# A change to a kernel

A Trainium2 kernel in raw Bass for eight cores. Each change is traced through the code before it is run; then its result is given, and at the end why.

## The inputs

From the reference program:

~~~python
kernel_name = 'mk_decoder_postln_d1_seqx_r4_c0ace6'
~~~

The reference program's inputs, by name, type and shape, before any split over the cores:

~~~text
x: float32 [4, 512, 256]
ctx_512: float32 [4, 1024, 128]
L0_attn_Wq: float32 [256, 1024]
L0_attn_Wk: float32 [256, 1024]
L0_attn_Wv: float32 [256, 1024]
L0_attn_Wo: float32 [1024, 256]
L0_attn_bo: float32 [256]
L0_xattn_Wk: float32 [256, 256]
L0_xattn_bk: float32 [256]
L0_xattn_Wq: float32 [256, 256]
L0_xattn_bq: float32 [256]
L0_xattn_Wv: float32 [256, 256]
L0_xattn_bv: float32 [256]
L0_xattn_Wck: float32 [128, 256]
L0_xattn_bck: float32 [256]
L0_xattn_Wcq: float32 [256, 256]
L0_xattn_bcq: float32 [256]
L0_xattn_Wcv: float32 [128, 256]
L0_xattn_bcv: float32 [256]
L0_xattn_Wp: float32 [256, 256]
L0_xattn_bp: float32 [256]
L0_ffn_w1: float32 [1024, 256]
L0_ffn_conv_w: float32 [1024, 1, 3]
L0_ffn_conv_b: float32 [1024]
L0_ffn_w2: float32 [256, 1024]
~~~

## The kernel

This version passes the check below. Parts that the changes do not touch are left out, as marked.

~~~python
from contextlib import ExitStack
import concourse.bass as bass
import numpy as np
from concourse import mybir
ALU = mybir.AluOpType
ACT = mybir.ActivationFunctionType
AX = mybir.AxisListType
F32 = mybir.dt.float32
F32R = mybir.dt.float32r
BF16 = mybir.dt.bfloat16
F16 = mybir.dt.float16
CORES = 8
P = 128
B, S, D = 4, 512, 256
CTX, CD = 1024, 128
H = 16
TT = S // P
KT = D // P
# ... lines 19 to 43 left out
BOTH = 2
# ... lines 45 to 50 left out
QUAD = 4
# ... lines 52 to 58 left out
def owners(units, who):
    count, out = {}, []
    for n in range(units):
        w = who(n)
        count[w] = count.get(w, 0) + 1
        out.append((w, count[w]))
    return out
def wide_blocks(u):
    return [(j, qt, c + (qt - j) * P) for j, c in WIDE_UNITS[u] for qt in range(j, TT)]
# ... lines 68 to 77 left out
def second_steps():
    steps = []
    for q in range(QUADS):
# ... lines 81 to 86 left out
        for near, p, u in order:
            steps.append(Step(len(steps), near, p, u))
# ... lines 89 to 91 left out
for _q in range(QUADS):
    _pairs = (2 * _q, 2 * _q + 1)
    GROUPS2 += [(False, (p,)) for p in _pairs] if _q in SINGLE_QUADS else [(False, _pairs)]
    GROUPS2.append((True, _pairs))
FIRST = [min(s.t for s in STEPS if s.near == near and s.pair in pairs) for near, pairs in GROUPS2]
GROUP_OF = {(near, p): g for g, (near, pairs) in enumerate(GROUPS2) for p in pairs}
LAST_OF, LAST_IN_SET, FIRST_IN_SET = {}, {}, {}
for _s in STEPS:
    LAST_OF[_s.near, _s.pair] = _s.t
    LAST_IN_SET[_s.set] = _s.t
    FIRST_IN_SET.setdefault(_s.set, _s.t)
TICKS = len(STEPS) + LAG
SLOT_ORDER = [(near, p) for near, pairs in GROUPS2 for p in pairs]
CLEARED = {one: n + 1 for n, one in enumerate(one for one in SLOT_ORDER if one[1] >= RING2)}
# ... lines 106 to 112 stand in the diff
    near, pairs = GROUPS2[g]
    if near:
        return ([("near_b", g, p, ab) for p in pairs for ab in range(BOTH)] + [("near_a", g, ab) for ab in range(BOTH)]
                + [("halo", g, 0)])
    return ([("cross", g, p, ab, tile, half) for p in pairs for tile in range(2) for half in range(2) for ab in range(BOTH)]
            + [("halo", g, half) for half in range(2)])
HALO_ITEM = 2 * QUAD
def turn_items(g):
    pairs = GROUPS2[g][1]
    first, many = BOTH * (pairs[0] % 2), BOTH * len(pairs)
    tiles = [[QUAD * tile + n for n in range(first, first + many)] for tile in range(2)]
    return ([tiles[0] + tiles[1]] if len(pairs) == 1 else tiles) + [[HALO_ITEM]]
def side_schedule():
    at = {}
    def put(t, unit):
        at.setdefault(t, []).append(unit)
    units = []
    for g in range(len(GROUPS2)):
        turn = FIRST[g] - TURN_AHEAD
        turns = [("turn", g, part) for part in range(len(turn_items(g)))]
# ... lines 133 to 136 left out
        for n, unit in enumerate(turns):
            put(turn + n, unit)
        units += [(unit, turn - TURN_LAG) for unit in group_units(g)]
# ... lines 140 to 148 left out
    for n, unit in enumerate(LATE_UNITS):
        put(quiet + n, unit)
    for quad in range(QUADS):
        for near in (False, True):
            c, half = divmod(quad, 2)
            t = LAST_IN_SET[2 * quad + int(near)] + LAG + 3
            if c > 0:
                t = max(t, FINISH_EARLY[near] + 3)
            put(t, ("join", near, c, half))
            if half == 1:
                FINISH.setdefault(FINISH_EARLY[near] if c == 0 else TICKS + int(near), []).append((near, c))
    order = [unit for t in sorted(at) for unit in at[t]]
    return order, at
# ... lines 162 to 168 stand in the diff
KEPT_AT = {unit: n + 1 for n, unit in enumerate(BY_ACT_SIDE)}
SIDE_TICKS = max(max(SIDE_AT), TICKS + 1) + 1
SIDE_OWN = owners(len(SIDE), lambda n: "act" if SIDE[n] in KEPT_AT else "dve")
def last_turn(g):
    return ("turn", g, len(turn_items(g)) - 1)
def last_halo(g):
# ... lines 175 to 187 stand in the diff
    out, turn = [], 0
# ... lines 189 to 194 stand in the diff
    return out
BANK2 = banks2()
BEFORE2 = [max((m for m in range(n) if BANK2[m] == BANK2[n]), default=None) for n in range(len(UNITS2))]
WIDE_TURNS = {(6, 1): 0, (7, 1): 1, (10, 1): 2, (11, 1): 3, (14, 1): 4, (15, 1): 5}
STAGED = [unit for unit in UNITS2 if unit[0] in ("q", "k", "cq", "ck")]
COLS = {"q": 0, "k": 1, "cq": 2, "ck": 3}
def decoder_layer(nc, a, out):
    ctx = ExitStack()
    with ctx:
        def sb(name, shape, dt, scope=ctx):
            return scope.enter_context(nc.sbuf_tensor(name, shape, dt))
        def sem(name):
            return ctx.enter_context(nc.semaphore(name))
# ... lines 208 to 213 left out
        own_mask = sb("own_mask", [P, TT, MASKED], F32R)
        halo_mask = sb("halo_mask", [P, TT, P], F32R)
        own = sb("own", [P, TT, NQ], F32)
        join = sb("join", [P, 2, P], F32)
        halo_valid = sb("halo_valid", [P, 1], F32)
        eps = sb("eps", [P, 1], F32)
# ... lines 220 to 234 left out
        xs = sb("xs", [P, TT, D], F32)
        x1 = xs
        xt = sb("xt", [P, KT, S], F32)
# ... lines 238 to 242 left out
        ct = sb("ct", [P, CTX], F32, wroom)
# ... lines 244 to 248 left out
        x2 = sb("x2", [P, 3, D], F32)
        x1_own = x2
        stats = sb("stats", [P, TT, 6], F32)
        mv = sb("mv", [P, TT, 2], F32)
        sd = sb("sd", [P, TT], F32)
        rstd = sb("rstd", [P, TT], F32)
# ... lines 255 to 261 left out
        mx = sb("mx", [P, GRP, TT], F32)
        halo_q = sb("halo_q", [P, 2 * RING2, P], F32R)
        nmx = sb("nmx", [P, GRP, 2, TT], F32R)
        nm = sb("nm", [2 * TT, GRP, P], F32R)
        rec = sb("rec", [P, 2, TT], F32)
# ... lines 267 to 279 left out
        y1t = sb("y1t", [P, 8, S], F32, arena)
# ... lines 281 to 283 left out
        wx = {n: sb(n, [P, KT, D], F32, arena) for n in ("wxq", "wxk", "wxv", "wxcq", "wxp")}
        wx["wxck"] = sb("wxck", [P, D], F32, arena)
        wx["wxcv"] = sb("wxcv", [P, D], F32, arena)
# ... lines 287 to 312 left out
        v64 = sb("v64", [P, H, TT, 193], BF16, vroom)
        vroom.close()
        vroom = ExitStack()
        v16 = sb("v16", [P, H, TT, V2], F32, vroom)
        vc16 = sb("vc16", [P, H, CTX // P, V2], F32, vroom)
        vroom.close()
        v_held = sb("v_held", [P, H * TT * 193], BF16)
# ... lines 320 to 323 left out
        own_mask_in = sb("own_mask_in", [P, TT, MASKED], F32, sroom)
        halo_mask_in = sb("halo_mask_in", [P, TT, P], F32, sroom)
# ... lines 326 to 348 left out
        y1 = sb("y1", [P, TT, H * DH1], F32, yroom)
# ... lines 350 to 354 left out
        yt = sb("yt", [P, KT, NQ], F32, yroom)
        yt_halo = sb("yt_halo", [P, KT, P], F32, yroom)
        yroom.close()
        y_held = sb("y_held", [P, TT * H * DH1], F32)
        del y_held
        ps = ctx.enter_context(nc.psum_tensor("ps", [P, 4, BANK], F32))
        ps_s = ctx.enter_context(nc.psum_tensor("ps_s", [P, 2, BANK], F32))
        ps_o = ctx.enter_context(nc.psum_tensor("ps_o", [P, 2, BANK], F32))
        staged = {("ck", 0): st_ck0, ("ck", 1): st_ck1, ("k", 0): st_k0, ("k", 1): st_k1,
                  ("q", 0): st_q0, ("q", 1): st_q1, ("cq", 0): st_cq0, ("cq", 1): st_cq1}
# ... lines 365 to 370 stand in the diff
        p1, p1_act, p1_dve = sem("p1"), sem("p1_act"), sem("p1_dve")
        v_a, v_b, v_c = sem("v_high"), sem("v_mid"), sem("v_low")
        qk_hi, slots_ready, x_bo = sem("qk_high"), sem("slots_ready"), sem("x_plus_bo")
        loaded = [sem(f"wide_loaded{s}") for s in range(GRP)]
        second_loaded = [sem(f"wide_second_loaded{s}") for s in range(GRP)]
        max_rows = [sem(f"wide_max_rows{s}") for s in range(GRP)]
        row_ready, row_read = sem("wide_row_ready"), sem("wide_row_read")
        maxed, max_turned, max_kept = sem("wide_maxed"), sem("wide_max_turned"), sem("wide_max_kept")
        scored, exped = sem("wide_scored"), sem("wide_exped")
        split_v, split_p = sem("wide_split_by_vector"), sem("wide_split_by_pool")
        summed, stored = sem("wide_summed"), sem("wide_stored")
        own2 = [("act", BY_ACT2.index(unit) + 1) if unit in BY_ACT2 else ("dve", BY_DVE2.index(unit) + 1)
                for unit in UNITS2]
        y_turned, y1t_kept, halo_spread = sem("y1_turned_early"), sem("y1t_kept_early"), sem("halo_spread")
        p2, p2_act, p2_dve = sem("p2"), sem("p2_act"), sem("p2_dve")
        st_hi, st_lo = sem("stage_high"), sem("stage_low")
        ln_var, ln_sd = sem("ln_var"), sem("ln_sd")
        x1_done = sem("x1_done")
        slots_set, v_ones = sem("slots_set"), sem("v_ones")
        head_loaded = [[sem(f"{kind}_loaded{s}") for s in range(RING2)] for kind in ("cross", "near")]
        side_ready, side_read = sem("side_ready"), sem("side_read")
        own_maxed, side_kept = sem("own_maxed"), sem("side_kept")
        halo_set, rows_cleared = sem("halo_set"), sem("rows_cleared")
        own_scored, own_exped = sem("own_scored"), sem("own_exped")
        own_summed, sums_kept, y_done = sem("own_summed"), sem("sums_kept"), sem("y_done")
        N3 = 16
        own3 = owners(N3, lambda n: "act" if n in (2, 3, 4, 14) else "dve")
        p3, p3_act, p3_dve = sem("p3"), sem("p3_act"), sem("p3_dve")
        d1_done, xq_done, diag_done = sem("d1_done"), sem("xq_done"), sem("diag_done")
        mid, conved, silued, absed, largest_in = (sem(n) for n in ("mid_tap", "conved", "silued", "absed", "largest_in"))
        h_scaled, hq_done, out_done = sem("h_scaled"), sem("hq_done"), sem("out_done")
# ... lines 402 to 412 left out
        def unit_bank(n):
            b = BANK2[n]
            return ps[:, b, :] if b < 4 else first_side_bank(b - 4)
        def first_side_bank(b):
            return ps_s[:, b, :] if b < 2 else ps_o[:, 3 - b, :]
        def v_dst(m):
            t = vc16 if m < 4 else v16
            at = 2 * (m if m < 4 else m - 4)
            return t[:, :, at:at + 2, 0:DH2].rearrange("p h t d -> p t h d")
# ... lines 422 to 425 left out
        def stage_of(m):
            which, c, half = STAGED[m]
            first, width = (0, NQ) if which in ("q", "cq") else (half * S, S)
# ... lines 429 to 437 left out
        def staged_bank(m):
            return unit_bank(AT2[STAGED[m]])
# ... lines 440 to 442 left out
        def _(eng):
# ... lines 444 to 453 left out
            for n, name in enumerate(("L0_attn_bo", "L0_xattn_bp")):
                setup.append((rows[:, n, :], a[name].partition_broadcast(P)))
            for n, name in enumerate(("L0_xattn_bq", "L0_xattn_bk", "L0_xattn_bcq", "L0_xattn_bck", "L0_xattn_bv",
                                      "L0_xattn_bcv")):
                setup.append((cols[:, n, :], a[name].rearrange("(c p) -> p c", p=P)))
# ... lines 459 to 469 left out
            def max_row(s):
                to = qk2[WIDE_MAX_ROW:WIDE_MAX_ROW + 2, s, 1, :]
                eng.dma_start(to.bitcast(F32).rearrange("r (a n) -> r a n", a=TT), nm[:, s, :].bitcast(F32))\
# ... lines 473 to 482 left out
            for g in range(GROUPS):
                for i in range(GRP):
                    if g + 1 < GROUPS:
                        eng.wait_ge(scored, (g * GRP + i + 1) * WIDE_U)
                        eng.wait_ge(p1_dve, 8 + 2 * (2 * (g + 1) + i % 2 + 1))
                        load_qk(i, g + 1)
                    if g * GRP + i + 2 < H:
                        eng.wait_ge(max_kept, g * GRP + i + 3)
                        max_row((i + 2) % GRP)
                    if g + 1 < GROUPS:
                        load_second(i, g + 1)
                    if (g, i) == (GROUPS - 1, 0):
                        eng.dma_start(cs[:], a["ctx_512"].rearrange("a (t p) d -> p (a t) d", p=P)).then_inc(c_in, 16)
                    if (g, i) == (GROUPS - 1, 1):
# ... lines 497 to 503 stand in the diff
            def staged_until(which, c):
                eng.wait_ge(st_lo, max(m for m, unit in enumerate(STAGED) if unit[0:2] == (which, c)) + 1)
            def load_keys(near, p):
                c, first = divmod(BOTH * p * DH2, P)
                src, to = staged["k" if near else "ck", c][first:first + BOTH * DH2], keys_of(near, p)
                for rows, part in ((slice(0, MIXED), src), (slice(MIXED, STACK), src[:, 0, :])):
                    eng.dma_start(to[rows, :].bitcast(F32), part.bitcast(F32)).then_inc(head_loaded[near][p % RING2], 16)
            def load_q(near, p):
                for ab in range(BOTH):
                    c, first = divmod((BOTH * p + ab) * DH2, P)
                    src, to = staged["q" if near else "cq", c][first:first + DH2], qpad_of(near, p, ab)
# ... lines 515 to 520 left out
            staged_until("ck", 0)
            for p in range(RING2):
                load_keys(False, p)
            staged_until("cq", 0)
# ... lines 525 to 545 left out
        def _(eng):
# ... lines 547 to 550 left out
            def turn(bank, src, n=4):
# ... lines 552 to 568 left out
            def turn_max(n):
# ... lines 570 to 574 left out
                elif n - 4 < 2 * (8 - EARLY):
                    eng.wait_ge(p1_dve, 8 + 2 * EARLY + n - 3)
                elif sum(1 for head, _ in WIDE_TURNS if head + 1 < n):
                    eng.wait_ge(y1t_kept, sum(1 for head, _ in WIDE_TURNS if head + 1 < n))
                eng.transpose(ps[0:2 * TT, 3, 0:P], nmx[:, n % GRP, :, :].bitcast(F32).rearrange("p r t -> p (r t)"),
# ... lines 580 to 624 left out
            for n in range(10):
                free(own1, n, p1_act, p1_dve)
                bank = bank1(n)
                if n < 2:
                    eng.wait_ge(x_in, 16)
                    mm = turn(bank, lambda t: xs[:, t, n * P:(n + 1) * P])
                else:
# ... lines 632 to 635 left out
                    for kt in range(KT):
                        mm = eng.matmul(bank, xt[:, kt, t * P:(t + 1) * P], wv[:, kt, half * 512:half * 512 + 512],
# ... lines 638 to 655 left out
            def project(n, bank):
                c, which = divmod(n - 10, 2)
                w = wk if which else wq
                for kt in range(KT):
                    mm = eng.matmul(bank, w[:, kt, c * P:(c + 1) * P], xt[:, kt, :],
# ... lines 661 to 678 left out
            def between(n, u):
# ... lines 680 to 682 left out
                elif u == 1 and 2 <= n < 2 + 2 * (8 - EARLY):
                    eng.wait_ge(max_kept, n + 2)
                    project(N1 + n - 2, ps[:, 3, :])
                elif (n, u) in WIDE_TURNS:
# ... lines 687 to 689 left out
                    turn(ps[:, 3, :], lambda t: y1[:, t, c * P:(c + 1) * P]).then_inc(y_turned, 1)
# ... lines 691 to 706 left out
            def unit2(n):
                kind, *what = UNITS2[n]
                if BEFORE2[n] is not None:
                    who, count = own2[BEFORE2[n]]
                    eng.wait_ge(p2_act if who == "act" else p2_dve, count)
                product2(kind, what, unit_bank(n)).then_inc(p2, 1)
            def product2(kind, what, bank):
                if kind == "ct":
                    if what[0] == 0:
                        eng.wait_ge(row_read, H * WIDE_R)
                        eng.wait_ge(max_kept, H)
                        eng.wait_ge(y1t_kept, len(WIDE_TURNS))
                        eng.wait_ge(c_in, 16)
                    mm = turn(bank, lambda t: cs[:, 4 * what[0] + t, :])
                elif kind == "y":
                    eng.wait_ge(stored, H)
# ... lines 723 to 739 stand in the diff
                elif kind == "cv":
                    for t in range(2):
                        at = 2 * what[0] + t
                        mm = eng.matmul(bank[:, t * D:(t + 1) * D], ct[:, at * P:(at + 1) * P], wx["wxcv"][:, :],
                                        start=True, stop=True)
                elif kind == "xo":
                    if what[0] == 0:
                        eng.wait_ge(x1_done, 1)
                    for t in range(TT):
                        mm = eng.matmul(bank[:, 0:NQ], x1[:, t, what[0] * P:(what[0] + 1) * P], own[:, t, :],
                                        start=(t == 0), stop=(t == TT - 1))
# ... lines 751 to 756 stand in the diff
                        mm = eng.matmul(bank[:, 0:src.shape[1]], wx["wx" + kind][:, kt, what[0] * P:(what[0] + 1) * P], src,
                                        start=(kt == 0), stop=(kt == KT - 1))
                elif kind == "v":
                    for t in range(2):
                        at = 2 * (what[0] - 4) + t
                        for kt in range(KT):
                            mm = eng.matmul(bank[:, t * D:(t + 1) * D], xt[:, kt, at * P:(at + 1) * P],
                                            wx["wxv"][:, kt, :], start=(kt == 0), stop=(kt == KT - 1))
                elif what[0] == 0:
                    for x, (c0, c1) in enumerate(TILE_COLS):
# ... lines 767 to 773 left out
            def emptied(unit):
                who, count = own2[AT2[unit]]
                eng.wait_ge(p2_act if who == "act" else p2_dve, count)
            for n in range(AT2["v", 4]):
                unit2(n)
            def keys(j, n=P):
                return slice(j * P, j * P + n)
            def side(n):
                kind, *what = SIDE[n]
# ... lines 783 to 786 left out
                if SIDE[n] in LATE_UNITS:
                    product2(kind, what, bank).then_inc(side_ready, 1)
                    return
                if kind in ("turn", "join"):
                    if kind == "turn":
                        g, part = what
# ... lines 793 to 800 left out
                    else:
                        near, c, half = what
# ... lines 803 to 807 left out
                g = what[0]
# ... lines 809 to 818 left out
                if kind == "cross":
                    p, ab, tile, half = what[1:]
                    c0, c1 = TILE_COLS[tile]
                    head_in(p)
                    mm = eng.matmul(bank, qpad_of(near, p, ab)[:, c0:c1], keys_of(near, p)[:, keys(half * TT, S)],
                                    start=True, stop=True)
                elif kind == "near_b":
                    p, ab = what[1:]
# ... lines 827 to 831 left out
                elif kind == "near_a":
                    ab = what[1]
# ... lines 834 to 840 left out
                else:
                    half = what[1]
                    eng.wait_ge(halo_set, SLOT_ORDER.index((near, pairs[-1])) + 1)
                    for p in pairs:
                        mm = eng.matmul(bank, halo_q[:, RING2 * int(near) + p % RING2, :],
                                        keys_of(near, p)[:, keys(half * TT, S)], start=(p == pairs[0]),
# ... lines 847 to 882 left out
                    first = s.u == 0 and x == 0
                    last = s.u == (NEAR_UNITS if s.near else CROSS_UNITS) - 1 and x == len(s.pieces) - 1
                    mm = eng.matmul(ps_o[V2 * strip:V2 * strip + V2, 0, q0:q0 + w], v,
                                    probs[:, s.t % PRING, ab, c:c + w], start=first, stop=last, skip_group_check=True)
                mm.then_inc(own_summed, 1)
            def keep_awake(n, bank):
                for _ in range(n):
                    eng.matmul(bank, identb[:, :], w1t[:, 0, 0:BANK], start=True, stop=True)
            eng.wait_ge(slots_set, 2)
            eng.wait_ge(v_ones, 1)
# ... lines 893 to 912 stand in the diff
                    own_weigh(k - 1)
            for tick in range(TICKS, SIDE_TICKS):
                sides(tick)
            def project(n, c):
                for x in range(2 if n == 0 else 1):
                    lhs = yt_halo[:, c, :] if n else yt[:, c, TILE_COLS[x][0]:TILE_COLS[x][1]]
                    mm = eng.matmul(out_bank(n, x), lhs, wx["wxp"][:, c, :], start=(c == 0), stop=(c == KT - 1))
                return mm
            eng.wait_ge(own_exped, len(STEPS))
            eng.wait_ge(y_done, 2)
            for n in range(2):
                project(n, 0)
            keep_awake(9, ps_o[:, 0, :])
            for n in range(N3):
                keep_awake(AWAKE.get(n, 0), ps_o[:, 0, :])
# ... lines 928 to 933 left out
                elif n in (2, 14):
                    eng.wait_ge(diag_done, 1 if n == 2 else 2)
                    tiles = 3 if n == 2 else 2
                    mm = eng.matmul(bank[:, 0:tiles * P], ones[:, :], diag[:, 0:tiles, :], start=True, stop=True)
                elif n < 5:
# ... lines 939 to 942 left out
                elif n < 13:
# ... lines 944 to 948 left out
                elif n == 13:
                    eng.wait_ge(largest_in, HC)
                    mm = turn(bank, lambda t: hmax[:, t * P:(t + 1) * P], 2)
                else:
                    for part in range(2):
                        eng.wait_ge(hq_done, part + 1)
                        for t in range(2):
                            for c in range(4 * part, 4 * part + 4):
                                mm = eng.matmul(ps[:, 2 + t, 0:D], hq[:, c, t * P:(t + 1) * P], w2t[:, c, :],
                                                start=(c == 0), stop=(c == HC - 1))
                mm.then_inc(p3, 1)
            eng.wait_ge(p3_dve, 12)
        @block.scalar
# ... lines 962 to 970 stand in the diff
            def v_part(v, at, src, done):
                t, half = divmod(v, 2)
                eng.activation(v64[:, 8 * half:8 * half + 8, t, at:at + 64], src.rearrange("p (h d) -> p h d", d=64),
                               ACT.Copy).then_inc(done, 1)
            for v in range(9):
                if v < 8:
                    eng.wait_ge(p1, 3 + v)
                    v_part(v, 0, bank1(v + 2), v_a)
                if v:
                    eng.wait_ge(p1_dve, v)
# ... lines 981 to 998 left out
            for t in range(H * WIDE_U):
# ... lines 1000 to 1008 left out
                elif u == 1 and 2 <= n < 2 + 2 * (8 - EARLY):
                    qk_high(2 * EARLY + n - 2, ps[:, 3, :])
                elif (n, u) in WIDE_TURNS:
# ... lines 1012 to 1014 left out
            def stage_hi(m):
                which, c, half = STAGED[m]
                w = NQ if which in ("q", "cq") else S
                eng.wait_ge(p2, AT2[STAGED[m]] + 1)
                eng.activation(stage_of(m)[:, 0, :], staged_bank(m)[:, 0:w], ACT.Identity,
                               bias=cols[:, COLS[which], c:c + 1]).then_inc(st_hi, 1)
            def copy2(unit, dst, w):
                n = AT2[unit]
                eng.wait_ge(p2, n + 1)
                eng.activation(dst, unit_bank(n)[:, 0:w], ACT.Copy).then_inc(p2_act, 1)
# ... lines 1025 to 1034 stand in the diff
            for n in range(KT):
                copy2(("xt", n), xt[:, n, :], S)
            for m in range(5, len(STAGED)):
                stage_hi(m)
            def keep_sums(which):
                eng.wait_ge(own_summed, LAST_IN_SET[which] // UNIT_STEPS + 1)
                eng.activation(sums[:, which, :], ps_o[:, 0, 0:NQ], ACT.Copy).then_inc(sums_kept, 1)
            def keep_side(unit):
                eng.wait_ge(side_ready, SIDE_INDEX[unit] + 1)
                bank = side_bank(SIDE_INDEX[unit])
                if unit[0] == "turn":
# ... lines 1046 to 1048 left out
            def keep_turn(bank, g, part):
# ... lines 1050 to 1053 left out
                if items == [HALO_ITEM]:
                    at = BOTH * (pairs[0] % 2)
                    from_halo = bank[STACK:ROWS2, 0:4 * QUAD].rearrange("p (n x) -> p n x", x=4)
                    op = eng.activation(rows[:, :, P:P + 4], from_halo[:, at:at + many, :], ACT.Copy)
# ... lines 1058 to 1073 left out
            for t in range(SIDE_TICKS):
                if t < len(STEPS):
                    s = STEPS[t]
                    eng.wait_ge(own_scored, s.t + 1)
                    if s.t >= PRING:
                        eng.wait_ge(own_summed, (s.t - PRING) // UNIT_STEPS + 1)
                    w = s.width
                    eng.activation(probs[:, s.t % PRING, :, 0:w], score_bank(s)[:, :, 0:w], ACT.Exp, scale=SCALE2)\
                       .then_inc(own_exped, 1)
                if kept < 2 * QUADS and LAST_IN_SET[kept] + LAG + 1 == t:
                    keep_sums(kept)
                    kept += 1
                for unit in SIDE_AT.get(t, []):
# ... lines 1087 to 1093 stand in the diff
                return eng.activation(dst[:, P:P + 4], src[:, 2 * P:3 * P:32], ACT.Copy)
            eng.wait_ge(d1_done, 1)
            for t in range(3):
                op = eng.activation(diag[:, t, :], ident[:, :], ACT.Copy, scale=d1[:, t:t + 1])
            op.then_inc(diag_done, 1)
            eng.wait_ge(p3, 3)
            natural(tokscale[:, :], bank2(2)[:, 0:3 * P]).then_inc(p3_act, 1)
            for n in (3, 4):
                eng.wait_ge(p3, n + 1)
                natural(xqt[:, n - 3, :], bank2(n).bitcast(BF16)[:, 0:3 * P]).then_inc(p3_act, 1)
# ... lines 1104 to 1108 left out
                eng.wait_ge(silued, c + 1)
                if c > 1:
                    eng.wait_ge(largest_in, c - 1)
                eng.activation(habs[:, c % 2, :], ht[:, c, :], ACT.Abs).then_inc(absed, 1)
            for c in range(HC):
                eng.wait_ge(p3_dve, 3 + c)
                eng.activation(runs_of(conv[:, c % 2, :]), hpad[:, c % 3, :, 1:1 + P], ACT.Identity,
                               bias=convb[:, c:c + 1], scale=convw[:, c, 1:2]).then_inc(mid, 1)
                if c:
                    silu(c - 1)
# ... lines 1119 to 1125 stand in the diff
        def _(eng):
            eng.memset(eps[:, :], EPS)
            eng.memset(mx_half[:], 0.0)
            eng.memset(mx_parts[:].bitcast(F32), 0.0)
            eng.drain()
            def row_max(n, r):
                eng.wait_ge(row_ready, n * WIDE_R + r + 1)
                s = n % GRP
                for qt, bank, c in WIDE_ROW_UNITS[r]:
                    op = eng.tensor_reduce(mx[:, s, qt:qt + 1], ps[:, bank, c:c + P * (qt + 1)], AX.X, ALU.max)
                op.then_inc(row_read, 1)
                if r == WIDE_R - 1:
                    eng.drain()
                    eng.tensor_scalar(nmx[:, s, 0, :], mx[:, s, :], -1.0, None, ALU.mult)
                    eng.drain()
# ... lines 1141 to 1143 left out
            def keep_max(n):
                eng.wait_ge(max_turned, n + 1)
                eng.tensor_copy(nm[:, n % GRP, :], ps[0:2 * TT, 3, 0:P]).then_inc(max_kept, 1)
# ... lines 1147 to 1152 left out
            def store(n):
                eng.wait_ge(summed, (n + 1) * WIDE_U)
                o = ps_o[:, n % 2, 0:TT * 65].rearrange("p (t c) -> p t c", c=65)
                eng.reciprocal(rec[:, n % 2, :], o[:, :, 64])
                eng.drain()
                h = wide_head(n // GRP, n % GRP)
                eng.tensor_tensor(y1[:, :, h * DH1:(h + 1) * DH1], o[:, :, 0:DH1],
                                  rec[:, n % 2, :].unsqueeze(2).broadcast_to([P, TT, DH1]), ALU.mult)\
                   .then_inc(stored, 1)
            def unit(t):
                n, u = divmod(t, WIDE_U)
                if u in WIDE_BY_VECTOR:
                    split(n, u)
                if u == 1 and 2 <= n < 2 + 2 * (8 - EARLY):
                    qk_low(2 * EARLY + n - 2, ps[:, 3, :])
                if u == 0 and n + 2 < H:
                    row_max(n + 2, 1)
                if u == 2 and n + 3 < H:
# ... lines 1171 to 1187 stand in the diff
            def scales(src, tiles, n, out_scale):
                eng.tensor_scalar(mc[:, 0:tiles], src, 1e-5, 1.0 / 127.0, ALU.max, ALU.mult)
                eng.drain()
                eng.reciprocal(inv[:, 0:tiles], mc[:, 0:tiles])
                eng.tensor_scalar(out_scale[:, 0:tiles], mc[:, 0:tiles], wscale[:, n:n + 1], None, ALU.mult)
                eng.drain()
            for v in range(8):
                if v in (4, 6):
                    n, w = (v - 4) // 2, (w1n, w2n)[(v - 4) // 2]
                    eng.wait_ge(i_weights, 32)
# ... lines 1198 to 1208 left out
            eng.drain()
            eng.reciprocal(winv[:, :], wscale[:, :])
            eng.drain()
            def quantise(n, step):
# ... lines 1213 to 1215 left out
                elif step == 1:
# ... lines 1217 to 1219 left out
                eng.drain()
# ... lines 1221 to 1243 left out
            def full(unit):
                n = AT2[unit]
                eng.wait_ge(p2, n + 1)
                return unit_bank(n)
            def stage_lo(m):
                which, c, half = STAGED[m]
                w = NQ if which in ("q", "cq") else S
                eng.wait_ge(st_hi, m + 1)
                eng.scalar_tensor_tensor(out=stage_of(m)[:, 1, :], in0=staged_bank(m)[:, 0:w],
                                         scalar=cols[:, COLS[which], c:c + 1],
                                         in1=stage_of(m)[:, 0, :].bitcast(F32), op0=ALU.add, op1=ALU.subtract)\
                   .then_inc(p2_dve, 1)
                eng.drain().then_inc(st_lo, 1)
            def v_keep(m):
                unit = ("cv" if m < 4 else "v", m)
                eng.tensor_copy(v_dst(m), full(unit).rearrange("p (t h d) -> p t h d", t=2, d=DH2)).then_inc(p2_dve, 1)
# ... lines 1260 to 1274 stand in the diff
                v_keep(m)
            stage_lo(4)
            v_keep(2)
            stage_lo(5)
            v_keep(3)
            for m in (6, 7, 8):
                stage_lo(m)
            def finish_maxima(g):
                halves = mx_half[:, 0], mx_half[:, 0 if GROUPS2[g][0] else 1]
                high, low = (mx_parts[:, g % 2, STACK + x::2] for x in range(2))
                eng.drain()
                eng.tensor_tensor(mx_own[:], *halves, ALU.max)
                eng.tensor_tensor(high, *halves, ALU.max)
                eng.drain()
                eng.tensor_tensor(low, mx_own[:], high.bitcast(F32), ALU.subtract).then_inc(own_maxed, 1)
            def side(n):
                kind, *what = SIDE[n]
# ... lines 1292 to 1295 left out
                if kind == "cross":
                    g, p, ab, tile, half = what
                    at = QUAD * tile + BOTH * (p % 2) + ab
                    op = eng.tensor_reduce(mx_half[:, half, at:at + 1], bank, AX.X, ALU.max)
                elif kind == "own":
                    t0, t1 = ((0, 2), (2, 3))[what[0]]
                    op = eng.tensor_tensor(x1_own[:, t0:t1, :], bank[:, 0:(t1 - t0) * D].rearrange("p (t d) -> p t d", d=D),
                                           rows[:, 1, :].unsqueeze(1).broadcast_to([P, t1 - t0, D]), ALU.add)
                elif kind == "near_b":
                    g, p, ab = what
                    at = QUAD + BOTH * (p % 2) + ab
                    op = eng.tensor_reduce(mx_half[:, 0, at:at + 1], bank, AX.X, ALU.max)
                elif kind == "near_a":
                    op = eng.tensor_reduce(mx_half[:, 0, what[1]:QUAD:BOTH], bank.rearrange("p (x n) -> p x n", x=BOTH),
                                           AX.X, ALU.max)
                else:
                    op = eng.tensor_reduce(mx_half[:, what[1], HALO_ITEM:HALO_ITEM + 1], bank, AX.X, ALU.max)
                op.then_inc(side_read, 1)
                if kind == "halo" and SIDE[n] == last_halo(what[0]):
                    finish_maxima(what[0])
            def finish(near, c):
                rec = rec_own[:, int(near), :]
                eng.wait_ge(side_kept, KEPT_AT["join", near, c, 1])
                eng.reciprocal(rec, rec)
                eng.drain()
# ... lines 1321 to 1323 left out
                eng.tensor_tensor(y_near[:], y_near[:], rec, ALU.mult)
                eng.drain()
                eng.scalar_tensor_tensor(out=yt[:, c, :], in0=y_near[:], scalar=cols[:, 4, c:c + 1], in1=yt[:, c, :],
                                         op0=ALU.add, op1=ALU.add)
                eng.drain()
                eng.tensor_copy(yt_halo[:, c, :].rearrange("p (x n) -> p x n", x=4),
                                yt[:, c, P:P + 4].unsqueeze(2).broadcast_to([P, 4, 32])).then_inc(y_done, 1)
            def sides(t):
                for one in SIDE_AT.get(t, []):
                    side(SIDE_INDEX[one])
# ... lines 1334 to 1345 stand in the diff
                eng.wait_ge(p3, n + 1)
# ... lines 1347 to 1353 stand in the diff
            scales(am[:, :], 3, 0, d1)
            eng.tensor_tensor(d1[:, 2:3], d1[:, 2:3], halo_valid[:, :], ALU.mult).then_inc(d1_done, 1)
            for t in range(3):
                eng.tensor_scalar(tq[:, t, :], x2[:, t, :], inv[:, t:t + 1], ROUND, ALU.mult, ALU.add)
            eng.drain()
            eng.tensor_scalar(tq[:], tq[:], ROUND + 127, ROUND - 128, ALU.min, ALU.max)
            eng.drain()
            eng.tensor_scalar(xq[:], tq[:], ROUND, None, ALU.subtract).then_inc(xq_done, 1)
            def scale(c):
                eng.wait_ge(p3, 6 + c)
# ... lines 1364 to 1379 left out
            for c in range(HC + 2):
# ... lines 1381 to 1387 left out
                eng.drain()
# ... lines 1389 to 1393 left out
            eng.drain()
# ... lines 1395 to 1399 left out
            for part in range(2):
# ... lines 1401 to 1404 left out
                eng.drain()
                if part == 1:
                    eng.wait_ge(h_scaled, 1)
                eng.tensor_scalar(h, h, ROUND, ROUND + 127, ALU.add, ALU.min)
                eng.drain()
                eng.tensor_scalar(hq[:, 4 * part:4 * part + 4, :], h, ROUND - 128, ROUND, ALU.max, ALU.subtract)\
                   .then_inc(hq_done, 1)
            eng.wait_ge(p3, 16)
            for t in range(2):
                op = eng.scalar_tensor_tensor(out=x2[:, t, :], in0=ps[:, 2 + t, 0:D], scalar=d2[:, t:t + 1],
# ... lines 1415 to 1421 stand in the diff
            for t in (ident, identb):
                eng.memset(t[:, :], 0.0)
            for t in (ones, mask_q, mask_k):
                eng.memset(t[:, :], 1.0 if t is ones else 0.0)
            eng.drain()
            for t in (ident, identb):
                eng.affine_select(out=t[:, :], in_=t[:, :], compare_op=ALU.not_equal, fill=1.0, base=0,
                                  pattern=[[-1, P]], channel_multiplier=1)
            eng.affine_select(out=mask_q[:, :], in_=mask_q[:, :], compare_op=ALU.is_ge, fill=NEG, base=0,
                              pattern=[[-1, P]], channel_multiplier=1)
            eng.affine_select(out=mask_k[:, :], in_=mask_k[:, :], compare_op=ALU.is_ge, fill=NEG, base=0,
                              pattern=[[1, P]], channel_multiplier=-1)
            eng.drain()
            eng.tensor_copy(identr[:, :], ident[:, :])
            eng.drain().then_inc(i_consts, 1)
# ... lines 1437 to 1445 left out
            eng.drain()
            eng.memset(qk2[64:96, :, 1, :].bitcast(F32), 0.0)
            eng.memset(qk2[64:128, :, 0, :].bitcast(F32), 1.0)
            eng.drain().then_inc(slots_ready, 1)
# ... lines 1450 to 1454 left out
            eng.tensor_tensor(xs[:], xs[:], rows[:, 0, :].unsqueeze(1).broadcast_to([P, TT, D]), ALU.add)\
# ... lines 1456 to 1468 left out
            eng.drain().then_inc(slots_set, 1)
            for t in (keys_c, keys_n):
                eng.memset(t[STACK:P].bitcast(F32), -1.0)
            eng.drain().then_inc(slots_set, 1)
            for t in (vc16, v16):
                eng.memset(t[:, :, :, DH2:V2], 1.0)
            eng.drain().then_inc(v_ones, 1)
            for kt in range(KT):
                eng.wait_ge(p2_act, own2[AT2["xo", kt]][1])
                eng.tensor_copy(xh[:, kt, :].rearrange("p (x n) -> p x n", x=4),
                                xo[:, kt, P:P + 4].unsqueeze(2).broadcast_to([P, 4, 32])).then_inc(halo_spread, 1)
            def spread_halo(near, p):
                s = p % RING2
                if p >= RING2:
                    eng.wait_ge(own_scored, LAST_OF[near, p - RING2] + 1)
                    eng.drain()
                    eng.memset((qpad_n if near else qpad_c)[STACK:P, BOTH * s:BOTH * s + BOTH, :].bitcast(F32), 0.0)
                    eng.drain().then_inc(rows_cleared, 1)
# ... lines 1487 to 1500 left out
SHAPES = {
# ... lines 1502 to 1507 left out
    'own': (S, NQ), 'own_mask': (P, TT, MASKED), 'halo_mask': (P, TT, P), 'join': (P, 2, P),
    'halo_valid': (P, 1),
}
def build_program():
    nc = bass.Bass("TRN2", target_bir_lowering=False)
    aps = {n: nc.dram_tensor(f"in_{n}", shape, F32, kind="ExternalInput").ap() for n, shape in SHAPES.items()}
    out = nc.dram_tensor("out_y", (2 * P, D), F32, kind="ExternalOutput").ap()
    decoder_layer(nc, aps, out)
    return nc
def constants(half):
# ... lines 1518 to 1526 left out
    own_mask = np.zeros((P, TT, MASKED), np.float32)
    halo_mask = np.zeros((P, TT, P), np.float32)
    for j in range(TT):
# ... lines 1530 to 1543 left out
def kernel(**inputs):
# ... lines 1545 to 1550 left out
    for core in range(CORES):
        b, half = divmod(core, 2)
        maps.append(dict(weights, **told[half], in_x=np.ascontiguousarray(x[b:b + 1]),
# ... lines 1554 to 1556 left out
    for core in range(CORES):
# ... lines 1558 to 1561 left out
~~~

## The check

Each version is built for the chip and then run in the instruction-level simulator with its race detector on. The run must end, and the outputs must be finite and agree with the reference within bounds. A version can fail by a data race, a semaphore race, a deadlock, NaN or inf, wrong values, a read of memory that it has not written, or a refusal by the build. The simulator fills memory that was never written with NaN and refuses most reads of bytes that still belong to an earlier tile.

## Change 1, to the kernel above

~~~diff
--- before.py
+++ after.py
@@ -106,7 +106,6 @@
 TURN_AHEAD = 5
 TURN_LAG = 3
 FINISH_EARLY = {False: 61, True: 64}
-REST = 2
 LATE_UNITS = [("own", 0), ("own", 1)]
 FINISH = {}
 def group_units(g):
@@ -162,7 +161,7 @@
 SIDE, SIDE_AT = side_schedule()
 SIDE_INDEX = {unit: n for n, unit in enumerate(SIDE)}
 FIRST_SIDES = SIDE_INDEX["turn", 0, 0]
-V_AT = (8, FIRST_SIDES)
+V_AT = FIRST_SIDES
 SIDE_BANK = [n % 4 if n < FIRST_SIDES else n % 3 for n in range(len(SIDE))]
 SIDE_BEFORE = [max((m for m in range(n) if SIDE_BANK[m] == SIDE_BANK[n]), default=None) for n in range(len(SIDE))]
 BY_ACT_SIDE = [unit for unit in SIDE if unit[0] in ("join", "turn")]
@@ -175,13 +174,13 @@
     return ("halo", g, 0 if GROUPS2[g][0] else 1)
 for _g in range(2, len(GROUPS2)):
     assert SIDE_INDEX[last_turn(_g - 2)] < SIDE_INDEX[last_halo(_g)]
-UNITS2 = [("ct", 0), ("ct", 1), ("y", 6), ("y", 7), ("ck", 0, 0), ("ck", 0, 1), ("out", 0), ("out", 1),
+UNITS2 = [("ct", 0), ("ct", 1), ("y", 6), ("y", 7), ("out", 0), ("ck", 0, 0), ("ck", 0, 1), ("out", 1),
           ("ck", 1, 0), ("ck", 1, 1), ("cv", 0), ("cv", 1), ("cv", 2), ("cv", 3), ("xo", 0), ("xo", 1), ("cq", 0, 0),
           ("xt", 0), ("xt", 1), ("k", 0, 0), ("q", 0, 0), ("cq", 1, 0),
           ("k", 1, 0), ("q", 1, 0), ("v", 4), ("v", 5)]
 AT2 = {unit: n for n, unit in enumerate(UNITS2)}
 BY_ACT2 = [("ct", 0), ("ct", 1), ("y", 6), ("xo", 0), ("xo", 1), ("xt", 0), ("xt", 1)]
-BY_DVE2 = [("y", 7), ("ck", 0, 0), ("ck", 0, 1), ("out", 0), ("out", 1), ("ck", 1, 0), ("ck", 1, 1), ("cv", 0), ("cv", 1),
+BY_DVE2 = [("y", 7), ("out", 0), ("ck", 0, 0), ("ck", 0, 1), ("out", 1), ("ck", 1, 0), ("ck", 1, 1), ("cv", 0), ("cv", 1),
            ("cq", 0, 0), ("cv", 2), ("k", 0, 0), ("cv", 3), ("q", 0, 0), ("cq", 1, 0), ("k", 1, 0), ("q", 1, 0),
            ("v", 4), ("v", 5)]
 def banks2():
@@ -189,6 +188,8 @@
     for kind, *what in UNITS2:
         if kind == "cv":
             out.append(4 + what[0])
+        elif kind == "v":
+            out.append(what[0] - 2)
         else:
             out.append(turn % 4)
             turn += 1
@@ -365,6 +366,7 @@
         i_loads, i_weights, i_consts, i_sums, i_total = (sem(n) for n in ("i_loads", "i_weights", "i_consts", "i_sums", "i_total"))
         i_wq, i_turned, i_kept, i_masks = sem("i_wq"), sem("i_turned"), sem("i_kept"), sem("i_masks")
         x_in, c_in, wo_in, w_in, wx_in, wv_in = sem("x_in"), sem("c_in"), sem("wo_in"), sem("w_in"), sem("wx_in"), sem("wv_in")
+        wxc_in = sem("wxc_in")
         y_out = sem("y_out")
         N1 = 10 + 2 * EARLY
         own1 = owners(N1, lambda n: "act" if n < 2 else "dve")
@@ -497,7 +499,7 @@
                         break
             eng.dma_start(wo[:], a["L0_attn_Wo"].rearrange("(c p) n -> p c n", p=P)).then_inc(wo_in, 16)
             for n, name in (("wxck", "L0_xattn_Wck"), ("wxcv", "L0_xattn_Wcv")):
-                eng.dma_start(wx[n][:], a[name]).then_inc(wx_in, 16)
+                eng.dma_start(wx[n][:], a[name]).then_inc(wxc_in, 16)
             for n, name in (("wxcq", "L0_xattn_Wcq"), ("wxk", "L0_xattn_Wk"), ("wxq", "L0_xattn_Wq"),
                             ("wxv", "L0_xattn_Wv"), ("wxp", "L0_xattn_Wp")):
                 eng.dma_start(wx[n][:], a[name].rearrange("(k p) n -> p k n", p=P)).then_inc(wx_in, 16)
@@ -723,17 +725,19 @@
                     mm = turn(bank, lambda t: y1[:, t, what[0] * P:(what[0] + 1) * P])
                 elif kind == "out":
                     if what[0] == 0:
-                        emptied(("y", 7))
                         eng.wait_ge(wo_in, 16)
                     for t in range(2):
                         at = 2 * what[0] + t
                         for c in range(8):
+                            if (at, c) == (0, 6):
+                                emptied(("y", 6))
+                                emptied(("y", 7))
                             mm = eng.matmul(bank[:, t * D:(t + 1) * D], y1t[:, c, at * P:(at + 1) * P], wo[:, c, :],
                                             start=(c == 0), stop=(c == 7))
                 elif kind == "ck":
                     if what == [0, 0]:
                         emptied(("ct", 1))
-                        eng.wait_ge(wx_in, 7 * 16)
+                        eng.wait_ge(wxc_in, 2 * 16)
                     c, half = what
                     mm = eng.matmul(bank, wx["wxck"][:, c * P:(c + 1) * P], ct[:, half * S:half * S + S],
                                     start=True, stop=True)
@@ -751,6 +755,8 @@
                 elif kind == "xt":
                     mm = turn(bank, lambda t: x1[:, t, what[0] * P:(what[0] + 1) * P])
                 elif kind in ("cq", "k", "q"):
+                    if (kind, what[0]) == ("cq", 0):
+                        eng.wait_ge(wx_in, 5 * 16)
                     emptied(("xt", 1) if kind == "k" else ("xo", 1))
                     for kt in range(KT):
                         src = xt[:, kt, :] if kind == "k" else xo[:, kt, :]
@@ -893,20 +899,18 @@
             eng.wait_ge(i_masks, 2)
             emptied(("cv", 3))
             for n, unit in enumerate(SIDE_AT[-1]):
-                if n == V_AT[0]:
+                if n == V_AT:
                     unit2(AT2["v", 4])
-                if n == V_AT[1]:
-                    unit2(AT2["v", 5])
                 side(n)
-                if unit == ("turn", 0, 0):
-                    emptied(("q", 1, 0))
-                    emptied(("xt", 1))
-                if n >= FIRST_SIDES:
-                    keep_awake(REST, unit_bank(AT2["q", 1, 0]))
-            emptied(("v", 5))
+            emptied(("cq", 1, 0))
+            emptied(("xt", 1))
             for tick in range(TICKS):
                 if tick < len(STEPS):
+                    if tick == 1:
+                        emptied(("v", 5))
                     own_score(STEPS[tick])
+                if tick == 0:
+                    unit2(AT2["v", 5])
                 sides(tick)
                 k, late = divmod(tick - LAG + 1, UNIT_STEPS)
                 if late == 0 and k > 0:
@@ -962,9 +966,9 @@
         def _(eng):
             def table_for(func):
                 eng.activation(unused[:, :], eps[:, :], func)
-            def norm_sd(n, tiles):
+            def norm_sd(n, t0, t1):
                 eng.wait_ge(ln_var, n)
-                eng.activation(sd[:, 0:tiles], mv[:, 0:tiles, 1], ACT.Sqrt, bias=eps[:, 0:1]).then_inc(ln_sd, 1)
+                eng.activation(sd[:, t0:t1], mv[:, t0:t1, 1], ACT.Sqrt, bias=eps[:, 0:1]).then_inc(ln_sd, 1)
             for n in range(2):
                 eng.wait_ge(p1, n + 1)
                 eng.activation(xt[:, n, :], bank1(n), ACT.Copy).then_inc(p1_act, 1)
@@ -1025,10 +1029,13 @@
             for n in range(2):
                 copy2(("ct", n), ct[:, n * S:n * S + S], S)
             copy2(("y", 6), y1t[:, 6, :], S)
-            for m in range(4):
+            table_for(ACT.Sqrt)
+            norm_sd(1, 0, 2)
+            for m in range(3):
                 stage_hi(m)
-            norm_sd(1, TT)
+            norm_sd(2, 2, TT)
             table_for(ACT.Exp)
+            stage_hi(3)
             for n in range(KT):
                 copy2(("xo", n), xo[:, n, :], NQ)
             stage_hi(4)
@@ -1087,7 +1094,7 @@
                     if unit in KEPT_AT:
                         keep_side(unit)
             assert kept == 2 * QUADS
-            norm_sd(2, 3)
+            norm_sd(3, 0, 3)
             table_for(ACT.Silu)
             def natural(dst, src):
                 eng.activation(tiles_of(dst), src[:, 0:2 * P].rearrange("p (s n) -> p s n", s=2), ACT.Copy)
@@ -1119,7 +1126,7 @@
             silu(HC - 1)
             eng.wait_ge(p3, 15)
             eng.activation(tokscale[:, 0:2 * P], bank2(14)[:, 0:2 * P], ACT.Copy).then_inc(p3_act, 1)
-            norm_sd(3, 2)
+            norm_sd(4, 0, 2)
             eng.wait_ge(out_done, 1)
             eng.dma_start(out.rearrange("(t p) d -> p t d", p=P), x2[:, 0:2, :]).then_inc(y_out, 16)
         @block.vector
@@ -1171,17 +1178,17 @@
                     row_max(n + 3, 0)
                 if u == 2 and n + 2 < H:
                     keep_max(n + 2)
-            def norm(x, tiles, nth):
-                for t in range(tiles):
+            def norm(x, t0, t1, nth):
+                for t in range(t0, t1):
                     eng.bn_stats(stats[:, t, :], x[:, t, :])
                 eng.drain()
-                for t in range(tiles):
+                for t in range(t0, t1):
                     op = eng.bn_aggr(mv[:, t, :], stats[:, t, :])
                 op.then_inc(ln_var, 1)
                 eng.wait_ge(ln_sd, nth)
-                eng.reciprocal(rstd[:, 0:tiles], sd[:, 0:tiles])
+                eng.reciprocal(rstd[:, t0:t1], sd[:, t0:t1])
                 eng.drain()
-                for t in range(tiles):
+                for t in range(t0, t1):
                     op = eng.tensor_scalar(x[:, t, :], x[:, t, :], mv[:, t, 0:1], rstd[:, t:t + 1],
                                            ALU.subtract, ALU.mult)
                 return op
@@ -1260,15 +1267,17 @@
             bank = full(("y", 7))
             eng.tensor_copy(y1t[:, 7, :], bank).then_inc(p2_dve, 1)
             eng.tensor_tensor(cols[:, 4, :], cols[:, 4, :], cols[:, 5, :], ALU.add)
-            for m in range(2):
-                stage_lo(m)
             eng.wait_ge(x_bo, 1)
             for n in range(2):
                 bank = full(("out", n))
                 eng.tensor_tensor(x1[:, 2 * n:2 * n + 2, :], bank.rearrange("p (t d) -> p t d", t=2),
                                   xs[:, 2 * n:2 * n + 2, :], ALU.add).then_inc(p2_dve, 1)
-            eng.drain()
-            norm(x1, TT, 1).then_inc(x1_done, 1)
+                eng.drain()
+                op = norm(x1, 2 * n, 2 * n + 2, n + 1)
+                if n == 0:
+                    for m in range(2):
+                        stage_lo(m)
+            op.then_inc(x1_done, 1)
             for m in (2, 3):
                 stage_lo(m)
             for m in range(2):
@@ -1334,12 +1343,11 @@
                 for what in FINISH.get(t, []):
                     finish(*what)
             for n, unit in enumerate(SIDE_AT[-1]):
-                if n == V_AT[0]:
+                if n == V_AT:
                     stage_lo(9)
+                    v_keep(4)
                 side(n)
-                if unit == ("turn", 0, 0):
-                    for m in (4, 5):
-                        v_keep(m)
+            v_keep(5)
             for tick in range(SIDE_TICKS):
                 sides(tick)
             for n, (t0, t1) in ((0, (0, 2)), (1, (2, 3))):
@@ -1347,7 +1355,7 @@
                 src = ps[:, 1:2, 0:D] if n else ps[:, 2:4, 0:D]
                 eng.tensor_tensor(x2[:, t0:t1, :], src, x1_own[:, t0:t1, :], ALU.add).then_inc(p3_dve, 1)
             eng.drain()
-            norm(x2, 3, 2)
+            norm(x2, 0, 3, 3)
             eng.drain()
             eng.tensor_reduce(am[:, :], x2[:], AX.X, ALU.max, apply_absolute_value=True)
             eng.drain()
@@ -1415,7 +1423,7 @@
                                               in1=x2[:, t, :], op0=ALU.mult, op1=ALU.add)
             op.then_inc(p3_dve, 1)
             eng.drain()
-            norm(x2, 2, 3).then_inc(out_done, 1)
+            norm(x2, 0, 2, 4).then_inc(out_done, 1)
             eng.drain()
         @block.gpsimd
         def _(eng):
~~~

### Trace

1. Hunks in order.
- `REST` is gone.
- `V_AT` becomes one index, `FIRST_SIDES`.
- `UNITS2` and `BY_DVE2` move `("out", 0)` before the first two `ck` units.
- `banks2` gives v4 and v5 `what[0] - 2`, which is ps 2 and 3.
- A new semaphore `wxc_in` counts the loads of wxck and wxcv.
- PE: the `emptied` waits move inside out0, ck waits `wxc_in` 32, and cq0 waits `wx_in` 80.
- PE: v4 is issued at `V_AT`, v5 after the scores of tick 0, `emptied(("cq", 1, 0))` stands before the ticks, `emptied(("v", 5))` stands at tick 1, and keep_awake leaves the side loop.
- ACT: `norm_sd(n, t0, t1)`, four calls, with a Sqrt table load before the first.
- DVE: `norm` takes a tile range. x1 is normalised in two halves, with `stage_lo(0)` and `stage_lo(1)` between them. v4 is kept at `V_AT`, v5 after the loop.

2. Banks by hand. 0 ct0 b0, 1 ct1 b1, 2 y6 b2, 3 y7 b3, 4 out0 b0, 5 ck00 b1, 6 ck01 b2, 7 out1 b3, 8 ck10 b0, 9 ck11 b1, 10-13 cv b4-7, 14 xo0 b2, 15 xo1 b3, 16 cq00 b0, 17 xt0 b1, 18 xt1 b2, 19 k00 b3, 20 q00 b0, 21 cq10 b1, 22 k10 b2, 23 q10 b3, 24 v4 b2, 25 v5 b3. `BEFORE2` uses the same list: out0 waits for ct0, ck00 for ct1, ck10 for out0, v4 for k10, v5 for q10. The guards follow the new banks.

3. Does DVE increment `p2_dve` in the order of `BY_DVE2`? The program gives y7 1, out0 2, ck00 3, ck01 4, out1 5, ck10 6, ck11 7, cv0 8, cv1 9, cq00 10, cv2 11, k00 12, cv3 13, q00 14, cq10 15, k10 16, q10 17, v4 18, v5 19. `BY_DVE2` lists the same. ACT's list is unchanged: ct0, ct1, y6, xo0, xo1, xt0, xt1.

4. Could out0 read y1t parts 6 and 7 too soon? It starts at c=0. At `(at, c) == (0, 6)` it waits for y6 (`p2_act` 3) and y7 (`p2_dve` 1). Parts 0 to 5 were covered by `wait_ge(y1t_kept, len(WIDE_TURNS))` = 6 at ct0. A wait inside an accumulation issues no other matmul, so the written bits of bank 0 stay as they were. Closed.

5. Weight semaphores. Two DMAs give `wxc_in` 32 and five give `wx_in` 80; each wait is the full total. No printed wait still wants 112.

6. Layer norm counts. `ln_var` rises on `norm` 1, 2, 3, 4; ACT calls `norm_sd(1, 0, 2)`, `(2, 2, TT)`, `(3, 0, 3)`, `(4, 0, 2)`; DVE waits `ln_sd` 1, 2, 3, 4. The halves touch disjoint columns of mv, sd and rstd. A drain stands between the add into x1 and `bn_stats`, another before `bn_aggr`, and another before rstd is used. `x1_done` rises only on the last operation of the second half; the first half's writes lie behind the drains of `stage_lo(0)`, `stage_lo(1)` and the second norm. In out1 the in-place xs slice 2:4 was not altered by the first half.

7. Cycle among the three engines? ACT: ct0, ct1, y6, `norm_sd(1)`. DVE: y7, out0, `ln_var` 1, wait `ln_sd` 1. PE's out0 needs only ct0, y6 and y7. Then ACT's `stage_hi(0..2)` needs ck00, ck01 and ck10; ck10 needs `p2_dve` 2, already given before norm 1. DVE's `stage_lo(0)` and `stage_lo(1)` need `st_hi` 1 and 2. out1 in b3 needs y7. ACT `norm_sd(2)` comes after `stage_hi(2)`, and DVE waits `ln_sd` 2. ck11 in b1 waits `p2_dve` 3, given by `stage_lo(0)`. `stage_hi(3)` follows `norm_sd(2)`, and DVE's `stage_lo(2)` and `stage_lo(3)` follow norm 2. No ring forms.

8. The v units. PE at `V_AT` issues v4 after `p2_dve` 16, which `stage_lo(8)` gives before DVE's side loop. DVE at the same index does `stage_lo(9)` (17) and `v_keep(4)` (`p2` 25). PE reaches that index needing only earlier sides, which DVE has read. Does a side before `V_AT` need q10 staged, now that `stage_lo(9)` comes later than 8? The first group is cross and reads cq and ck data; its halo sides wait on the first slots of `halo_set`. The sync queue's loads of q for the near heads are partly left out, so only the printed order, `ck` then `cq` first, supports this. q10 is near and chunk 1.

9. v5: PE issues it after `own_score(STEPS[0])`, once `p2_dve` 17 is reached. DVE's `v_keep(5)` waits `p2` 26 after the loop. Step 0's score needs maxima and turns from the loop, all before `v_keep(5)` on DVE, and nothing printed in it needs a later DVE action. Then PE's `emptied(("v", 5))` at tick 1 wants 19. DVE gives it without needing `sides(0)`. No ring.

10. Are v4 and v5 in a bank that sides or step 0 use? `score_bank` and `side_bank` are left out. `SIDE_BEFORE` matches indices of n % 4 with those of n % 3, which fits sides held in `first_side_bank` 0 to 2 (ps_s 0, ps_s 1, ps_o 1). Scores would then take ps 0:2 and 2:4. The old code also fits: v in ps 0 and 1 was emptied before tick 0, and ps 3 served keep_awake. Now step 0 in ps 0 and 1 needs q00 (14) and cq10 (15); `emptied(("cq", 1, 0))` gives 15. Step 1 in ps 2 and 3 needs v4 and v5, which 19 gives. The PSUM page of the Trainium skill makes a shared bank × quadrant a collision; these waits separate the users.

11. Could v5 at tick 0 read bytes that something now overwrites? It reads xt and wxv. ACT's first write of probs may run beside it, since `own_scored` 1 precedes v5. The declaration of probs is left out, so an alias with the arena cannot be settled; nothing printed shows one. Readers of v16: own_weigh comes LAG ticks later, after tick 1's wait for 19. The dropped keep_awake wrote only scratch results.

12. Weighing: counts, banks, norms and queues agree on the printed lines. The riskiest new access is v5's product into ps 3 beside scoring, closed by q10's `BEFORE2` wait before it and `emptied(("v", 5))` at tick 1. What remains open is an unseen alias or sync wait. The forecast is a pass.

Verdict before the run: it passes the check (chance of passing: 80 in 100).

### Result

The version passed the check.

## Why change 1 passed

A near version failed with a data race:

~~~text
RaceCondition: Single-core race (core 0)
READ(y1t) without proper synchronization with prior op WRITE(y1t) which is Activation instruction #99, but this READ is only synchronized with Activation instructions through #97.
Prior Instruction I-3507 : ACT Activation out=[dt.float32@y1t_set+3072:[[4096, 128], [1, 512]]] in=[dt.float32@ps_set+1024:[[2048, 128], [1, 512]], 0, 1, 0] func=ActivationFunctionType.Copy  update:S[p2_act]++1
[cut]
~~~

From that version to this one:

~~~diff
--- before.py
+++ after.py
@@ -726,9 +726,11 @@
                 elif kind == "out":
                     if what[0] == 0:
-                        emptied(("y", 7))
                         eng.wait_ge(wo_in, 16)
                     for t in range(2):
                         at = 2 * what[0] + t
                         for c in range(8):
+                            if (at, c) == (0, 6):
+                                emptied(("y", 6))
+                                emptied(("y", 7))
                             mm = eng.matmul(bank[:, t * D:(t + 1) * D], y1t[:, c, at * P:(at + 1) * P], wo[:, c, :],
                                             start=(c == 0), stop=(c == 7))
~~~

The easiest place to break was the early `("out", 0)`. In the passing kernel it was unit 6, in ps bank 2. Its `BEFORE2` unit was `("y", 6)`, so `unit2` waited for `p2_act` 3, and `emptied(("y", 7))` covered part 7.

Moved to unit 4, it lands in bank 0. Its guard becomes `("ct", 0)`, which is only `p2_act` 1, and the bank guard no longer covers y1t part 6.

The near version kept just `emptied(("y", 7))`, a DVE count that does not order ACT's copy. Its message fits: the write at `y1t_set+3072` is part 6 (6 × 512), read from `ps_set+1024`, which is bank 2. The read was ordered only through Activation #97, the `("ct", 0)` copy if #99 is `("y", 6)`. The reading matmul is not named; likely it is out0 at c = 6.

Here `emptied(("y", 6))` and `emptied(("y", 7))` stand before `(at, c) == (0, 6)`. Parts 0 to 5 were covered at ct0 by `y1t_kept` 6. The deciding rule comes from the code and the message: a bank guard orders a part of y1t only if its wait leaves PE synchronized with the instructions of the engine that copied that part through that copy.

The trace in hindsight. The forecast was right. Step 4 decided it: parts 6 and 7 are waited for at c = 6 and the rest at ct0. It did not record that bank 2's `BEFORE2` wait had covered part 6 before.

Step 1 is false in "the `emptied` waits move inside out0": only the y7 wait moved, and the y6 wait is new. Step 10 is false in "sides held in `first_side_bank` 0 to 2": `SIDE_BANK` is n % 4 before `FIRST_SIDES`, so 0 to 3.

Steps 8 to 11 rested partly on left-out queue waits, score banks and the place of probs. The pass settles these doubts for the simulator only; a chip run is not run.

To carry over. When a unit moves in a rotating PSUM bank order, recompute its bank predecessor, and check whether the old predecessor's wait also ordered an SBUF operand that the unit reads.
